# A change to a kernel

A Trainium2 kernel in Tile for eight cores. Each change is traced through the code before it is run; then its result is given, and at the end why.

## The inputs

From the reference program:

~~~python
kernel_name = 'mk_sandwich_d1_jaxref_r4_8dcafb'
~~~

The reference program's inputs, by name, type and shape, before any split over the cores:

~~~text
L0_attn_x: bfloat16 [2, 2048, 256]
L0_attn_norm_w: bfloat16 [256]
L0_attn_in_proj_w: bfloat16 [1024, 256]
L0_attn_conv_w: bfloat16 [512, 4]
L0_attn_conv_b: bfloat16 [512]
L0_attn_x_proj_w: bfloat16 [48, 512]
L0_attn_dt_proj_w: bfloat16 [512, 16]
L0_attn_dt_proj_b: bfloat16 [512]
L0_attn_A_log: bfloat16 [512, 16]
L0_attn_D: bfloat16 [512]
L0_attn_out_proj_w: bfloat16 [256, 512]
L0_ffn_w1_w: bfloat16 [1024, 256]
L0_ffn_w1_s: bfloat16 [1024]
L0_ffn_w2_w: bfloat16 [1024, 256]
L0_ffn_w2_s: bfloat16 [1024]
L0_ffn_h1_w: bfloat16 [1024, 1024]
L0_ffn_h1_s: bfloat16 [1024]
L0_ffn_h2_w: bfloat16 [1024, 1024]
L0_ffn_h2_s: bfloat16 [1024]
L0_ffn_w3_w: bfloat16 [256, 1024]
L0_ffn_w3_s: bfloat16 [256]
~~~

## The kernel

This version passes the check below.

~~~python
import numpy as np
from concourse import mybir
import concourse.bass as bass
F = mybir.dt.float32
B = mybir.dt.bfloat16
AF = mybir.ActivationFunctionType
OP = mybir.AluOpType
G = [list(range(8))]
ALL = ("core_a", "core_b", "hbm")
NCH = 4
W = 64
CT = 8 * W
def input_shard_spec():
    return {
        "L0_attn_A_log": (("core_b", "hbm"), None),
        "L0_ffn_w1_w": (ALL, None),
        "L0_ffn_w1_s": (ALL,),
        "L0_ffn_w2_w": (ALL, None),
        "L0_ffn_w2_s": (ALL,),
        "L0_ffn_h1_w": (ALL, None),
        "L0_ffn_h1_s": (ALL,),
        "L0_ffn_h2_w": (ALL, None),
        "L0_ffn_h2_s": (ALL,),
        "L0_ffn_w3_w": (None, ALL),
    }
def kernel(tc, ins, outs):
    nc = tc.nc
    ins = {k: v[tuple(slice(None) for _ in v.shape)] for k, v in ins.items()}
    x = ins["L0_attn_x"]
    out = outs[0]
    pid = nc.partition_id()
    bat = pid // 4
    prev = (pid + 7) % 8
    bc_dram = [nc.dram_tensor("bc_dram0", [32, 2, 8, W], B), nc.dram_tensor("bc_dram1", [32, 6, 8, W], B)]
    from contextlib import ExitStack
    with ExitStack() as st:
        cst = st.enter_context(tc.sbuf_pool(name="cst", bufs=1))
        psY = st.enter_context(tc.psum_pool(name="psY", bufs=2))
        psF = st.enter_context(tc.psum_pool(name="psF", bufs=2))
        psS = st.enter_context(tc.psum_pool(name="psS", bufs=1))
        psB = st.enter_context(tc.psum_pool(name="psB", bufs=1))
        sc = st.enter_context(tc.sbuf_pool(name="sc", bufs=3))
        st.enter_context(tc.manual_schedule())
        ff = st.enter_context(tc.sbuf_pool(name="ff", bufs=2))
        pre_cm = tc.sbuf_pool(name="pre", bufs=1)
        pre = pre_cm.__enter__()
        def ps1():
            return psB.tile([128, 512], F, name="sb")
        def ps1p():
            return psS.tile([128, 512], F, name="s1")
        def ps2():
            return psF.tile([128, 2, 512], F, name="f2")
        ident = cst.tile([128, 128], B, name="ident")
        nc.gpsimd.memset(ident[:], 1.0)
        nc.gpsimd.affine_select(out=ident[:], in_=ident[:], compare_op=OP.is_equal, fill=0.0, base=0,
                                pattern=[[-1, 128]], channel_multiplier=1)
        mhalf = cst.tile([128, 8], F, name="mhalf")
        nc.gpsimd.memset(mhalf[:], -0.5)
        wsrc = pre.tile([128, 512], B, name="wsrc")
        nc.vector.memset(wsrc[:], 0.0)
        ones = cst.tile([1, 512], B, name="ones")
        nc.vector.memset(ones[:], 1.0)
        xt = cst.tile([128, NCH, 256], B, name="xt")
        xh = pre.tile([6, 256], B, name="xh")
        xh2 = pre.tile([18, 256], B, name="xh2")
        wn = pre.tile([128, 8, 256], B, name="wn")
        cw = pre.tile([128, 4, 4], B, name="cw")
        def load_x(eng, b, c0, c1):
            xb = x[b].rearrange("(c r i) e -> i c r e", c=NCH, r=8)
            eng.dma_start(out=xt[b * W:(b + 1) * W, c0:c1, :].unsqueeze(2), in_=xb[:, c0:c1, bass.ds(pid, 1), :])
        def load_halo(eng, b, c):
            off = prev * W + (W - 3) if c == 0 else pid * W + (c * CT - 3)
            s = c * 2 + b if c == 0 else c * 2 + b - 2
            t = xh if c == 0 else xh2
            eng.dma_start(out=t[3 * s:3 * s + 3, :], in_=x[b, bass.ds(off, 3), :])
        nc.gpsimd.dma_start(out=cw[:], in_=ins["L0_attn_conv_w"].rearrange("(o p) k -> p o k", p=128))
        load_x(nc.sync, 0, 0, 1)
        load_x(nc.scalar, 1, 0, 1)
        nc.sync.dma_start(out=wn[:, 0:4, :], in_=ins["L0_attn_in_proj_w"][0:512, :].rearrange("(o p) i -> p o i", p=128))
        load_halo(nc.scalar, 0, 0)
        load_halo(nc.scalar, 1, 0)
        rows = pre.tile([6, 128], B, name="rows")
        nc.scalar.dma_start(out=rows[4:6, :], in_=ins["L0_attn_norm_w"].rearrange("(o p) -> o p", p=128))
        nc.scalar.dma_start(out=rows[0:4, :], in_=ins["L0_attn_D"].rearrange("(o p) -> o p", p=128))
        msk = pre.tile([6, 1], F, name="msk")
        mtab = np.ones((8, 6, 1), np.float32)
        mtab[0, 0:6] = 0.0
        mdr = nc.inline_tensor(mtab, name="mtab")
        nc.scalar.dma_start(out=msk[:], in_=mdr[bass.ds(pid, 1), :, :].rearrange("a p o -> (a p) o"))
        cb_row = pre.tile([1, 512], B, name="cb_row")
        nc.scalar.dma_start(out=cb_row[:], in_=ins["L0_attn_conv_b"].unsqueeze(0))
        act0 = pre.tile([1, 8], B, name="act0")
        nc.scalar.activation(out=act0[:], in_=ones[:, 0:8], func=AF.Silu)
        for k in range(16):
            p = ps2()
            nc.tensor.matmul(p[:, 0, :], lhsT=ident[:], rhs=wsrc[:], start=True, stop=True)
        xpn = pre.tile([48, 512], B, name="xpn")
        nc.sync.dma_start(out=xpn[:], in_=ins["L0_attn_x_proj_w"])
        dwn = pre.tile([128, 4, 16], B, name="dwn")
        nc.sync.dma_start(out=dwn[:], in_=ins["L0_attn_dt_proj_w"].rearrange("(o p) r -> p o r", p=128))
        db_row = pre.tile([1, 512], B, name="db_row")
        nc.sync.dma_start(out=db_row[:], in_=ins["L0_attn_dt_proj_b"].unsqueeze(0))
        al = pre.tile([128, 16], B, name="al")
        nc.sync.dma_start(out=al[:], in_=ins["L0_attn_A_log"])
        for b in range(2):
            load_x(nc.sync, b, 1, 4)
        nc.sync.dma_start(out=wn[:, 4:8, :], in_=ins["L0_attn_in_proj_w"][512:1024, :].rearrange("(o p) i -> p o i", p=128))
        for c in range(1, NCH):
            for b in range(2):
                load_halo(nc.sync, b, c)
        opn = pre.tile([128, 2, 512], B, name="opn")
        nc.sync.dma_start(out=opn[:], in_=ins["L0_attn_out_proj_w"].rearrange("(o p) d -> p o d", p=128))
        fs = pre.tile([6, 128], B, name="fs")
        for k, nm in enumerate(("w1_s", "w2_s", "h1_s", "h2_s")):
            nc.sync.dma_start(out=fs[k:k + 1, :], in_=ins["L0_ffn_" + nm].unsqueeze(0))
        nc.sync.dma_start(out=fs[4:6, :], in_=ins["L0_ffn_w3_s"].rearrange("(o p) -> o p", p=128))
        fw = pre.tile([128, 2, 256], B, name="fw")
        nc.sync.dma_start(out=fw[:, 0, :], in_=ins["L0_ffn_w1_w"])
        nc.sync.dma_start(out=fw[:, 1, :], in_=ins["L0_ffn_w2_w"])
        fh = pre.tile([128, 2, 1024], B, name="fh")
        nc.sync.dma_start(out=fh[:, 0, :], in_=ins["L0_ffn_h1_w"])
        nc.sync.dma_start(out=fh[:, 1, :], in_=ins["L0_ffn_h2_w"])
        f3 = pre.tile([128, 2, 128], B, name="f3")
        nc.sync.dma_start(out=f3[:], in_=ins["L0_ffn_w3_w"].rearrange("(o p) i -> p o i", p=128))
        A = cst.tile([128, 16], F, name="A")
        EPS1 = 1e-5
        EPS2 = 1.1920928955078125e-07
        bg = []
        busy = [False]
        now = [0.0]
        def spawn(it, front=False):
            bg.insert(0 if front else len(bg), [it, now[0]])
        def tick(dt):
            now[0] += dt
            for e in list(bg):
                while e[1] <= now[0]:
                    try:
                        e[1] = max(e[1], now[0] - 0.7) + next(e[0])
                    except StopIteration:
                        bg.remove(e)
                        break
        def drain(it):
            for _ in it:
                pass
        def exchange(dst, src, stream, lat=3.5, **kw):
            while busy[0]:
                yield 0.5
            busy[0] = True
            cm = tc.collective(replica_groups=G, shared_outs=[dst], sems=1, stream=stream)
            cc = cm.__enter__()
            n = cc.remote_dma_broadcast_einops(dst, src, remote_sem=cc.sems[0], **kw)
            yield lat
            cc.wait_inc(cc.sems[0], n, acquire=[dst])
            cm.__exit__(None, None, None)
            busy[0] = False
        ready = {}
        mv = pre.tile([128, 5, 2], F, name="mv")
        nc.gpsimd.memset(mv[:], 1.0)
        hT = pre.tile([128, 2, NCH, 2, W + 3], B, name="hT")
        r1 = cst.tile([128, 5], F, name="r1")
        xn = cst.tile([128, NCH, 256], B, name="xn")
        def stats(src, np_, col):
            s6 = ff.tile([128, 6], F, name="s6")
            nc.vector.bn_stats(out=s6[:np_, :], in_=src)
            nc.vector.bn_aggr(out=mv[:np_, col, :], in_=s6[:np_, :])
        rr = pre.tile([128, 5], F, name="rr")
        rt = pre.tile([128, 5], F, name="rt")
        def rms_rstd(c0, c1):
            nc.vector.tensor_scalar(out=rt[:, c0:c1], in0=mv[:, c0:c1, 1], scalar1=1.0 + EPS2, scalar2=EPS1 * EPS2,
                                    op0=OP.mult, op1=OP.add)
            nc.gpsimd.tensor_tensor(out=rr[:, c0:c1], in0=rt[:, c0:c1], in1=mhalf[:, c0:c1], op=OP.pow)
        def normed(src, np_, col):
            h = ff.tile([128, 256], B, name="hb")
            nc.vector.tensor_scalar(out=h[:np_, :], in0=src, scalar1=mv[:np_, col, 0:1], scalar2=rr[:np_, col:col + 1],
                                    op0=OP.subtract, op1=OP.mult)
            return h
        def tok_T(c, h):
            p = ps1()
            pb = p[:].bitcast(B)
            for kk in range(2):
                nc.tensor.transpose(pb[:, kk * 128:(kk + 1) * 128], h[:, kk * 128:(kk + 1) * 128], ident[:])
            yield 1.5
            nc.vector.tensor_copy(
                out=hT[:, :, c, :, 3:],
                in_=pb[:, 0:256].rearrange("p (k b i) -> p k b i", k=2, b=2))
        def halo_T(h, np_, c0, c1):
            p = ps1()
            pb = p[:].bitcast(B)
            for kk in range(2):
                nc.tensor.transpose(pb[:, kk * np_:(kk + 1) * np_], h[:np_, kk * 128:(kk + 1) * 128],
                                    ident[0:np_, 0:np_])
            yield 1.5
            nc.vector.tensor_copy(out=hT[:, :, c0:c1, :, 0:3].rearrange("p k c b t -> p k (c b) t"),
                                  in_=pb[:, 0:2 * np_].rearrange("p (k s t) -> p k s t", k=2, t=3))
        cols = cst.tile([128, 6], F, name="cols")
        dg = pre.tile([128, 4, 4, 128], B, name="dg")
        def mk_dg(o, eng):
            eng.tensor_tensor(
                out=dg[:, o, :, :], in0=ident[:].unsqueeze(1).to_broadcast([128, 4, 128]),
                in1=cw[:, o, :].unsqueeze(2).to_broadcast([128, 4, 128]), op=OP.mult)
        wT = pre.tile([128, 2, 2, 512], B, name="wT")
        def in_wT(h):
            p = ps2()
            for kk in range(2):
                pb = p[:, kk, :].bitcast(B)
                for o in range(4):
                    nc.tensor.transpose(pb[:, o * 128:(o + 1) * 128], wn[:, h * 4 + o, kk * 128:(kk + 1) * 128], ident[:])
            return p
        def in_wT_fin(h, p):
            nc.scalar.activation(out=wT[:, h, 0, :], in_=p[:, 0, :].bitcast(B)[:, 0:512], func=AF.Copy, scale=cols[:, 4:5])
            nc.vector.tensor_scalar(out=wT[:, h, 1, :], in0=p[:, 1, :].bitcast(B)[:, 0:512], scalar1=cols[:, 5:6],
                                    scalar2=None, op0=OP.mult)
        xpT = pre.tile([128, 4, 64], B, name="xpT")
        nc.gpsimd.memset(xpT[:], 0.0)
        dwT = pre.tile([16, 4, 128], B, name="dwT")
        uu = pre.tile([128, 4, NCH, 2, W + 3], B, name="uu")
        uc = cst.tile([128, 4, NCH, 128], B, name="uc")
        sz = cst.tile([128, 4, NCH, 128], B, name="sz")
        def hview(kk, c0, c1, t):
            return hT[:, kk, c0:c1, :, t:t + W].rearrange("p c b t -> p (c b) t")
        def u_mm(dst, o, c0, c1):
            for kk in range(2):
                nc.tensor.matmul(dst, lhsT=wT[:, 0, kk, o * 128:(o + 1) * 128],
                                 rhs=hT[:, kk, c0:c1, :, :].rearrange("p c b t -> p (c b t)"),
                                 start=(kk == 0), stop=(kk == 1))
        def conv_mm(dst, o, c0, c1):
            w = (c1 - c0) * 128
            nc.tensor.matmul(dst, lhsT=cb_row[:, o * 128:(o + 1) * 128], rhs=ones[:, :w], start=True, stop=False)
            for t in range(4):
                nc.tensor.matmul(dst, lhsT=dg[:, o, t, :],
                                 rhs=uu[:, o, c0:c1, :, t:t + W].rearrange("p c b t -> p (c b) t"),
                                 start=False, stop=(t == 3))
        def u_fin(p, q, c0, c1, eng):
            n = (c1 - c0) * 2 * (W + 3)
            f = eng.copy if eng is nc.scalar else eng.tensor_copy
            f(out=uu[:, 2 * q:2 * q + 2, c0:c1, :, :].rearrange("p o c b t -> p o (c b t)"), in_=p[:, :, :n])
        def x_mm(dst, c0, c1):
            for o in range(4):
                nc.tensor.matmul(dst, lhsT=xpT[:, o, :], rhs=uc[:, o, c0:c1, :].rearrange("p c n -> p (c n)"),
                                 start=(o == 0), stop=(o == 3))
        def dt_mm(dst, o, xdt, w):
            nc.tensor.matmul(dst, lhsT=dwT[:, o, :], rhs=xdt[:, :w], start=True, stop=False)
            nc.tensor.matmul(dst, lhsT=db_row[:, o * 128:(o + 1) * 128], rhs=ones[:, :w], start=False, stop=True)
        rA = [cst.tile([128, 8, 2, 1, W], B, name="rA0"), cst.tile([128, 8, 2, 3, W], B, name="rA1")]
        sA = [pre.tile([128, 8, 2, 1, W], B, name="sA0"), pre.tile([128, 8, 2, 3, W], B, name="sA1")]
        xbc = [pre.tile([64, 128], B, name="xbc0"), pre.tile([64, 384], B, name="xbc1")]
        xdts = [pre.tile([16, 128], B, name="xdt0"), pre.tile([16, 384], B, name="xdt1")]
        def send_bc(part, **kw):
            yield from exchange(bc_dram[part][:], xbc[part][32:64, :].rearrange("p (s i) -> p s i", i=W), "bc",
                                repeat="R n s i -> S n s R i", **kw)
        def send_dt(part):
            yield from exchange(rA[part][:].rearrange("p r q c i -> p r (q c i)"),
                                sA[part][:].rearrange("p r q c i -> p r (q c i)"), "a2a",
                                rearrange="R p S f -> S p R f")
        def fin_dt(part, v, o0, o1, eng):
            c0, c1 = (0, 1) if part == 0 else (1, 4)
            sv = sA[part][:].rearrange("p (b o) q c i -> p q o c b i", b=2)
            for o in range(o0, o1):
                ov = sv[:, 0, o, :, :, :]
                nc.scalar.activation(out=ov, in_=v[:, o - o0, :].rearrange("p (c b i) -> p c b i", b=2, i=W),
                                     func=AF.Softplus)
                eng.tensor_tensor(out=sv[:, 1, o, :, :, :], in0=ov,
                                  in1=uc[:, o, c0:c1, :].rearrange("p c (b i) -> p c b i", b=2), op=OP.mult)
        def startup():
            mk_dg(2, nc.gpsimd)
            stats(xt[:, 0, :], 128, 1)
            stats(xh[:, :], 6, 0)
            mk_dg(0, nc.vector)
            rms_rstd(0, 2)
            mk_dg(1, nc.vector)
            nc.vector.tensor_tensor(out=rr[0:6, 0:1], in0=rr[0:6, 0:1], in1=msk[:, :], op=OP.mult)
            mk_dg(3, nc.gpsimd)
            h0 = normed(xt[:, 0, :], 128, 1)
            hh0 = normed(xh[:, :], 6, 0)
            p = ps1()
            pb = p[:].bitcast(B)
            nc.tensor.transpose(pb[:, 0:6], rows[:, :], ident[0:6, 0:6])
            nc.vector.tensor_copy(out=cols[:], in_=pb[:, 0:6])
            pw = in_wT(0)
            in_wT_fin(0, pw)
            drain(tok_T(0, h0))
            drain(halo_T(hh0, 6, 0, 1))
            ps = [ps2(), ps2()]
            for o in range(4):
                u_mm(ps[o // 2][:, o % 2, 0:2 * (W + 3)], o, 0, 1)
            u_fin(ps[0], 0, 0, 1, nc.scalar)
            u_fin(ps[1], 1, 0, 1, nc.vector)
            p = ps1()
            pb = p[:].bitcast(B)
            for o in range(4):
                nc.tensor.transpose(pb[:, o * 48:(o + 1) * 48], xpn[:, o * 128:(o + 1) * 128], ident[0:48, 0:48])
            pv = pb[:, 0:192].rearrange("p (o n) -> p o n", o=4)
            nc.vector.tensor_copy(out=xpT[:, :, 0:16], in_=pv[:, :, 0:16])
            nc.vector.tensor_copy(out=xpT[:, :, 32:64], in_=pv[:, :, 16:48])
            p = ps1p()
            pb = p[:].bitcast(B)
            for o in range(4):
                nc.tensor.transpose(pb[0:16, o * 128:(o + 1) * 128], dwn[:, o, :], ident[:])
            nc.vector.tensor_copy(out=dwT[:].rearrange("p a b -> p (a b)"), in_=pb[0:16, 0:512])
            p = ps2()
            v = p[:, 0, :].rearrange("p (o n) -> p o n", o=4)
            for o in range(4):
                conv_mm(v[:, o, :], o, 0, 1)
            nc.scalar.activation(out=uc[:, :, 0, :], in_=v, func=AF.Silu)
            for c in range(1, NCH):
                stats(xt[:, c, :], 128, c + 1)
            stats(xh2[:, :], 18, 0)
            rms_rstd(0, 5)
            p = ps1()
            x_mm(p[0:64, 0:128], 0, 1)
            nc.vector.tensor_copy(out=xdts[0][:], in_=p[0:16, 0:128])
            nc.vector.tensor_copy(out=xbc[0][32:64, :], in_=p[32:64, 0:128])
            p = ps2()
            v = p[:, 0, :].rearrange("p (o n) -> p o n", o=4)
            for o in range(4):
                dt_mm(v[:, o, :], o, xdts[0], 128)
            hs_ = [normed(xt[:, c, :], 128, c + 1) for c in (1, 2)]
            fin_dt(0, v, 0, 4, nc.vector)
            drain(send_bc(0))
            drain(send_dt(0))
            drain(tok_T(1, hs_[0]))
            drain(tok_T(2, hs_[1]))
            drain(tok_T(3, normed(xt[:, 3, :], 128, 4)))
            drain(halo_T(normed(xh2[:, :], 18, 0), 18, 1, 4))
            nc.scalar.activation(out=A[:], in_=al[:], func=AF.Exp)
            nc.vector.tensor_scalar(out=A[:], in0=A[:], scalar1=-1.0, scalar2=None, op0=OP.mult)
        def pre1():
            w = 384
            n = 6 * (W + 3)
            ps = [ps2(), ps2()]
            for o in range(4):
                u_mm(ps[o // 2][:, o % 2, :n], o, 1, 4)
                yield 0.5
            u_fin(ps[0], 0, 1, 4, nc.scalar)
            u_fin(ps[1], 1, 1, 4, nc.vector)
            yield 1.4
            ps = [ps2(), ps2()]
            for o in range(4):
                conv_mm(ps[o // 2][:, o % 2, :w], o, 1, 4)
                yield 1.0
            pz = ps1()
            for kk in range(2):
                pb = pz[:].bitcast(B)
                for o in range(4):
                    nc.tensor.transpose(pb[:, kk * 512 + o * 128:kk * 512 + (o + 1) * 128],
                                        wn[:, 4 + o, kk * 128:(kk + 1) * 128], ident[:])
            for q in range(2):
                nc.scalar.activation(out=uc[:, 2 * q:2 * q + 2, 1:4, :].rearrange("p o c n -> p o (c n)"),
                                     in_=ps[q][:, :, :w], func=AF.Silu)
            yield 0.7
            pb = pz[:].bitcast(B)
            for kk in range(2):
                nc.vector.tensor_scalar(out=wT[:, 1, kk, :], in0=pb[:, kk * 512:(kk + 1) * 512],
                                        scalar1=cols[:, 4 + kk:5 + kk], scalar2=None, op0=OP.mult)
            yield 2.0
            p = ps1()
            x_mm(p[0:64, 0:w], 1, 4)
            ps = [ps2(), ps2()]
            for q in range(2):
                for o in range(2):
                    for kk in range(2):
                        nc.tensor.matmul(ps[q][:, o, :],
                                         lhsT=wT[:, 1, kk, (q * 2 + o) * 128:(q * 2 + o + 1) * 128],
                                         rhs=hview(kk, 0, 4, 3), start=(kk == 0), stop=(kk == 1))
            yield 0.7
            nc.vector.tensor_copy(out=xdts[1][:], in_=p[0:16, 0:w])
            nc.vector.tensor_copy(out=xbc[1][32:64, :], in_=p[32:64, 0:w])
            yield 0.7
            for q in range(2):
                nc.scalar.activation(out=sz[:, q * 2:q * 2 + 2, :, :].rearrange("p o c n -> p o (c n)"), in_=ps[q][:],
                                     func=AF.Silu)
            ps = [ps2(), ps2()]
            for o in range(4):
                dt_mm(ps[o // 2][:, o % 2, :w], o, xdts[1], w)
            yield from send_bc(1, lat=2.0)
            ready["bc1"] = True
            for q in range(2):
                fin_dt(1, ps[q][:, :, :w], q * 2, q * 2 + 2, nc.gpsimd)
            yield 3.0
            yield from send_dt(1)
            ready["pre"] = True
        opT = cst.tile([128, 4, 256], B, name="opT")
        ucd = cst.tile([128, 4, NCH, 128], B, name="ucd")
        def misc():
            p = ps1()
            pb = p[:].bitcast(B)
            for d in range(4):
                for o in range(2):
                    nc.tensor.transpose(pb[:, d * 256 + o * 128: d * 256 + (o + 1) * 128],
                                        opn[:, o, d * 128:(d + 1) * 128], ident[:])
            yield 0.7
            nc.scalar.copy(out=opT[:].rearrange("p a b -> p (a b)"), in_=pb[:, :])
            t = pre.tile([128, 4], F, name="t4")
            nc.vector.tensor_scalar(out=t[:], in0=mv[:, 1:5, 1], scalar1=EPS1, scalar2=None, op0=OP.add)
            nc.gpsimd.tensor_tensor(out=r1[:, 0:4], in0=t[:], in1=mhalf[:, 0:4], op=OP.pow)
            for o in range(4):
                yield 0.7
                nc.vector.scalar_tensor_tensor(out=ucd[:, o, :, :], in0=uc[:, o, :, :], scalar=cols[:, o:o + 1],
                                               in1=sz[:, o, :, :], op0=OP.mult, op1=OP.mult)
            for c in range(NCH):
                yield 0.7
                nc.vector.tensor_scalar(out=xn[:, c, :], in0=xt[:, c, :], scalar1=mv[:, c + 1, 0:1],
                                        scalar2=r1[:, c:c + 1], op0=OP.subtract, op1=OP.mult)
        fT = cst.tile([128, 22, 128], B, name="fT")
        wA = []
        def ffn_weights():
            fsc = cst.tile([128, 6], F, name="fsc")
            p = ps1()
            pb = p[:].bitcast(B)
            nc.tensor.transpose(pb[:, 0:6], fs[:, :], ident[0:6, 0:6])
            yield 1.4
            nc.vector.tensor_copy(out=fsc[:], in_=pb[:, 0:6])
            fd = pre.tile([128, 6, 128], B, name="fd")
            for k in range(6):
                nc.vector.tensor_scalar(out=fd[:, k, :], in0=ident[:], scalar1=fsc[:, k:k + 1], scalar2=None,
                                        op0=OP.mult)
            srcs = [(fw[:, 0, 0:128], 0), (fw[:, 0, 128:256], 0), (fw[:, 1, 0:128], 1), (fw[:, 1, 128:256], 1)]
            srcs += [(fh[:, 0, k * 128:(k + 1) * 128], 2) for k in range(8)]
            srcs += [(fh[:, 1, k * 128:(k + 1) * 128], 3) for k in range(8)]
            srcs += [(f3[:, 0, :], 4), (f3[:, 1, :], 5)]
            for g in range(0, 22, 4):
                p = ps1()
                m = min(4, 22 - g)
                for k in range(m):
                    s, d = srcs[g + k]
                    nc.tensor.matmul(p[:, k * 128:(k + 1) * 128], lhsT=s, rhs=fd[:, d, :], start=True, stop=True)
                yield 1.4
                nc.scalar.copy(out=fT[:, g:g + m, :].rearrange("p a b -> p (a b)"), in_=p[:, 0:m * 128])
        def ffn_gather():
            pre_cm.__exit__(None, None, None)
            late = st.enter_context(tc.sbuf_pool(name="late", bufs=1))
            for i, (lo, hi) in enumerate(((0, 4), (4, 12), (12, 20), (20, 22))):
                t = late.tile([128, 8, hi - lo, 128], B, name="wA%d" % i)
                wA.append(t)
            for i, (lo, hi) in enumerate(((0, 4), (4, 12), (12, 20), (20, 22))):
                yield from exchange(wA[i][:].rearrange("p r a b -> p r (a b)"),
                                    fT[:, lo:hi, :].rearrange("p a b -> p (a b)"), "w", repeat="R p f -> S p R f",
                                    lat=8.0 if hi - lo == 8 else 3.5)
                ready["w%d" % i] = True
        state = cst.tile([128, 16], F, name="state")
        nc.gpsimd.memset(state[:], 0.0)
        yr = [None] * NCH
        yps = [None] * NCH
        NG = NCH * 4
        bbt, cbt, dbt, hst = {}, {}, {}, {}
        dat, hct = {}, {}
        def loc(c):
            return (0, 0) if c == 0 else (1, c - 1)
        def load_bc(s):
            if s >= NG:
                return
            c, g = divmod(s, 4)
            part, k = loc(c)
            for d, q, nm in ((bbt, 0, "bb"), (cbt, 1, "cb")):
                t = sc.tile([128, 4, CT], B, name=nm)
                src = bc_dram[part][q * 16 + g * 4:q * 16 + g * 4 + 4, bass.ds(bat + 2 * k, 1), :, :]
                nc.sync.dma_start(out=t[:], in_=src.rearrange("n s r i -> n (s r i)").unsqueeze(0)
                                  .to_broadcast([128, 4, CT]))
                d[s] = t
        def rview(c, q):
            part, k = loc(c)
            return rA[part][:, :, q, k, :]
        def emit_exp(q):
            if q >= NG * 4:
                return
            c, n = divmod(q, 16)
            t = sc.tile([128, 8, W], F, name="da", bufs=14)
            nc.scalar.activation(out=t[:], in_=rview(c, 0), func=AF.Exp, scale=A[:, n:n + 1])
            dat[q] = t
        def on_pool(s):
            return s % 5 == 2
        def emit_db(s, k):
            if s >= NG:
                return
            c, g = divmod(s, 4)
            if k == 0:
                dbt[s] = sc.tile([128, 4, 8, W], B, name="db", bufs=2)
            bv = bbt[s][:].rearrange("p n (r i) -> p n r i", r=8)
            if on_pool(s):
                nc.gpsimd.tensor_tensor(out=dbt[s][:, k, :, :], in0=bv[:, k, :, :], in1=rview(c, 1), op=OP.mult)
            elif k == 1:
                nc.vector.tensor_tensor(out=dbt[s][:], in0=bv,
                                        in1=rview(c, 1).unsqueeze(1).to_broadcast([128, 4, 8, W]), op=OP.mult)
        def emit_scan(q):
            s, k = divmod(q, 4)
            c, g = divmod(s, 4)
            n = g * 4 + k
            if k == 0:
                hst[s] = sc.tile([128, 4, CT], B, name="hs", bufs=2)
            nc.vector.tensor_tensor_scan(
                out=hst[s][:, k, :], data0=dat.pop(q)[:].rearrange("p r i -> p (r i)"),
                data1=dbt[s][:, k, :, :].rearrange("p r i -> p (r i)"),
                initial=state[:, n:n + 1], op0=OP.mult, op1=OP.add)
        def emit_hc(q):
            s, k = divmod(q, 4)
            c, g = divmod(s, 4)
            t = sc.tile([128, CT], B, name="hc", bufs=6)
            nc.gpsimd.tensor_tensor(out=t[:], in0=hst[s][:, k, :], in1=cbt[s][:, k, :], op=OP.mult)
            hct[q] = t
            if k == 3 and c < NCH - 1:
                nc.gpsimd.tensor_copy(out=state[:, g * 4:g * 4 + 4], in_=hst[s][:, :, CT - 1])
        def emit_ysum(q):
            if q < 0:
                return
            c, n = divmod(q, 16)
            if n == 0:
                yps[c] = psY.tile([128, CT], F, name="yps")
            nc.tensor.matmul(yps[c][:], lhsT=ident[:], rhs=hct.pop(q)[:], start=(n == 0), stop=(n == 15))
            if n == 15:
                spawn(post(c), front=True)
        def rstd(src):
            s6 = ff.tile([128, 6], F, name="s6")
            m = ff.tile([128, 2], F, name="m2")
            nc.vector.bn_stats(out=s6[:], in_=src)
            nc.vector.bn_aggr(out=m[:], in_=s6[:])
            e = ff.tile([128, 1], F, name="e1")
            nc.vector.tensor_scalar(out=e[:], in0=m[:, 1:2], scalar1=EPS1, scalar2=None, op0=OP.add)
            r = ff.tile([128, 1], F, name="rs")
            nc.gpsimd.tensor_tensor(out=r[:], in0=e[:], in1=mhalf[:, 0:1], op=OP.pow)
            yield 2.1
            return m, r
        def post(c):
            yield 1.4
            ys = ff.tile([128, 8, W], B, name="ys")
            nc.scalar.copy(out=ys[:].rearrange("p r i -> p (r i)"), in_=yps[c][:])
            yield 1.0
            yrt = ff.tile([128, 8, W], B, name="yr")
            yield from exchange(yrt[:], ys[:], "y", rearrange="R p S f -> S p R f")
            yield 0.3
            while ready.get("half1") or "misc" not in ready:
                yield 0.7
            ready["half1"] = True
            g = ff.tile([128, 4, 2, W], B, name="g")
            nc.vector.tensor_tensor(out=g[:].rearrange("p o b i -> p b o i"),
                                    in0=yrt[:].rearrange("p (b o) i -> p b o i", b=2),
                                    in1=sz[:, :, c, :].rearrange("p o (b i) -> p b o i", b=2), op=OP.mult)
            po = ps1p()
            nc.tensor.matmul(po[:, :256], lhsT=ident[:], rhs=xn[:, c, :], start=True, stop=False)
            for o in range(4):
                nc.tensor.matmul(po[:, :256], lhsT=ucd[:, o, c, :], rhs=opT[:, o, :], start=False, stop=False)
            for o in range(4):
                nc.tensor.matmul(po[:, :256], lhsT=g[:, o, :, :].rearrange("p b i -> p (b i)"), rhs=opT[:, o, :],
                                 start=False, stop=(o == 3))
            yield 2.5
            m1, ra = yield from rstd(po[:, :256])
            x1 = ff.tile([128, 256], F, name="x1", bufs=4)
            nc.vector.scalar_tensor_tensor(out=x1[:], in0=po[:, :256], scalar=ra[:], in1=xt[:, c, :],
                                           op0=OP.mult, op1=OP.add)
            k1 = ff.tile([128, 1], F, name="k1", bufs=4)
            nc.vector.tensor_tensor(out=k1[:], in0=m1[:, 0:1], in1=ra[:], op=OP.mult)
            m, r = yield from rstd(x1[:])
            hb = ff.tile([128, 256], B, name="hb")
            nc.vector.tensor_scalar(out=hb[:], in0=x1[:], scalar1=m[:, 0:1], scalar2=r[:], op0=OP.subtract, op1=OP.mult)
            pt_ = ps1p()
            pb_ = pt_[:].bitcast(B)
            for kk in range(2):
                nc.tensor.transpose(pb_[:, kk * 128:(kk + 1) * 128], hb[:, kk * 128:(kk + 1) * 128], ident[:])
            yield 1.5
            hbT = ff.tile([128, 2, 128], B, name="hbT", bufs=4)
            nc.vector.tensor_copy(out=hbT[:].rearrange("p a b -> p (a b)"), in_=pb_[:, 0:256])
            ready["half1"] = False
            while ready.get("half2") or "w0" not in ready:
                yield 0.7
            ready["half2"] = True
            w12, wh1, wh2, w3 = wA
            p1 = psF.tile([128, 8, 128], F, name="f2")
            p2 = psF.tile([128, 8, 128], F, name="f2")
            for h, pp in ((0, p1), (2, p2)):
                for o in range(8):
                    for kk in range(2):
                        nc.tensor.matmul(pp[:, o, :], lhsT=w12[:, o, h + kk, :], rhs=hbT[:, kk, :], start=(kk == 0),
                                         stop=(kk == 1))
                yield 1.4
            a1 = ff.tile([128, 8, 128], B, name="a1")
            nc.scalar.activation(out=a1[:], in_=p1[:], func=AF.Silu)
            yield 3.0
            nc.vector.tensor_tensor(out=a1[:], in0=a1[:], in1=p2[:], op=OP.mult)
            prev_a = a1
            yield 1.4
            for wi, wgt in ((1, wh1), (2, wh2)):
                while "w%d" % wi not in ready:
                    yield 0.7
                ph = psF.tile([128, 8, 128], F, name="f2")
                for o in range(8):
                    for kk in range(8):
                        nc.tensor.matmul(ph[:, o, :], lhsT=wgt[:, o, kk, :], rhs=prev_a[:, kk, :],
                                         start=(kk == 0), stop=(kk == 7))
                    yield 0.7
                yield 0.7
                a2 = ff.tile([128, 8, 128], B, name="a2")
                nc.scalar.activation(out=a2[:], in_=ph[:], func=AF.Gelu)
                prev_a = a2
                yield 2.5
            while "w3" not in ready:
                yield 0.7
            pq = ps1()
            for kk in range(8):
                nc.tensor.matmul(pq[:, :256], lhsT=prev_a[:, kk, :], rhs=w3[:, kk, :, :].rearrange("p a b -> p (a b)"),
                                 start=(kk == 0), stop=(kk == 7))
            ready["half2"] = False
            yield 2.0
            m, r = yield from rstd(pq[:, :256])
            k2 = ff.tile([128, 1], F, name="k2")
            nc.vector.scalar_tensor_tensor(out=k2[:], in0=m[:, 0:1], scalar=r[:], in1=k1[:], op0=OP.mult, op1=OP.add)
            f = ff.tile([128, 256], F, name="fo")
            nc.vector.scalar_tensor_tensor(out=f[:], in0=pq[:, :256], scalar=r[:], in1=x1[:], op0=OP.mult, op1=OP.add)
            ob = ff.tile([128, 256], B, name="ob")
            nc.vector.tensor_scalar(out=ob[:], in0=f[:], scalar1=k2[:], scalar2=None, op0=OP.subtract)
            og = ff.tile([128, 8, 256], B, name="og")
            yield 0.7
            yield from exchange(og[:], ob[:], "o", repeat="R p f -> S p R f")
            for b in range(2):
                nc.sync.dma_start(
                    out=out[b, c * CT:(c + 1) * CT, :].rearrange("(r i) e -> i r e", r=8),
                    in_=og[b * W:(b + 1) * W, :, :])
        def background():
            yield from pre1()
            yield from misc()
            ready["misc"] = True
            while "fT" not in ready:
                yield 0.7
            yield from ffn_gather()
        def wprep():
            yield 6.0
            yield from ffn_weights()
            ready["fT"] = True
        startup()
        spawn(background())
        spawn(wprep())
        LAG = 3
        AHEAD = 10
        nl = ne = 0
        def need(key):
            while key not in ready:
                tick(0.7)
        for q in range(NG * 4):
            s, k = divmod(q, 4)
            while nl <= min(s + 2, NG - 1) and (nl < 4 or "bc1" in ready or nl <= s + 1):
                if nl >= 4:
                    need("bc1")
                load_bc(nl)
                nl += 1
            if q == 0:
                for i in range(4):
                    emit_exp(i)
                    emit_db(0, i)
                ne = 4
            if q >= 12:
                need("pre")
            for i in range(2):
                if ne < min(q + AHEAD, NG * 4) and (ne < 16 or "pre" in ready):
                    emit_exp(ne)
                    ne += 1
            tick(0.7)
            emit_scan(q)
            emit_hc(q)
            emit_db(s + 1, k)
            emit_ysum(q - LAG)
            tick(0.7)
        for q in range(NG * 4 - LAG, NG * 4):
            emit_ysum(q)
        while bg:
            tick(0.7)
~~~

## The check

Each version is built for the chip and then run in the instruction-level simulator with its race detector on. The run must end, and the outputs must be finite and agree with the reference within bounds. A version can fail by a data race, a semaphore race, a deadlock, NaN or inf, wrong values, a read of memory that it has not written, or a refusal by the build. The simulator fills memory that was never written with NaN and refuses most reads of bytes that still belong to an earlier tile. Tile gives a tile its slot at its first write; tiles of one tag take their slots in the order in which the code first writes them, while other ready work may be reordered; a deadlock over slots is found when the kernel is built.

## Change 1, to the kernel above

~~~diff
--- before.py
+++ after.py
@@ -142,17 +142,23 @@
         def drain(it):
             for _ in it:
                 pass
-        def exchange(dst, src, stream, lat=3.5, **kw):
+        def open_ex(dsts, stream):
             while busy[0]:
                 yield 0.5
             busy[0] = True
-            cm = tc.collective(replica_groups=G, shared_outs=[dst], sems=1, stream=stream)
-            cc = cm.__enter__()
-            n = cc.remote_dma_broadcast_einops(dst, src, remote_sem=cc.sems[0], **kw)
-            yield lat
-            cc.wait_inc(cc.sems[0], n, acquire=[dst])
+            cm = tc.collective(replica_groups=G, shared_outs=dsts, sems=len(dsts), stream=stream)
+            return cm, cm.__enter__()
+        def close_ex(ex, pairs, **kw):
+            cm, cc = ex
+            for sem, (dst, src) in zip(cc.sems, pairs):
+                n = cc.remote_dma_broadcast_einops(dst, src, remote_sem=sem, **kw)
+                cc.wait_inc(sem, n, acquire=[dst])
             cm.__exit__(None, None, None)
             busy[0] = False
+        def exchange(dst, src, stream, lat=3.5, **kw):
+            ex = yield from open_ex([dst], stream)
+            close_ex(ex, [(dst, src)], **kw)
+            yield lat
         ready = {}
         mv = pre.tile([128, 5, 2], F, name="mv")
         nc.gpsimd.memset(mv[:], 1.0)
@@ -372,12 +378,18 @@
             ps = [ps2(), ps2()]
             for o in range(4):
                 dt_mm(ps[o // 2][:, o % 2, :w], o, xdts[1], w)
-            yield from send_bc(1, lat=2.0)
+            exb = yield from open_ex([bc_dram[1][:]], "bc")
+            yield 0.7
+            close_ex(exb, [(bc_dram[1][:], xbc[1][32:64, :].rearrange("p (s i) -> p s i", i=W))],
+                     repeat="R n s i -> S n s R i")
             ready["bc1"] = True
+            exa = yield from open_ex([rA[1][:]], "a2a")
+            yield 1.4
             for q in range(2):
-                fin_dt(1, ps[q][:, :, :w], q * 2, q * 2 + 2, nc.gpsimd)
-            yield 3.0
-            yield from send_dt(1)
+                fin_dt(1, ps[q][:, :, :w], q * 2, q * 2 + 2, nc.vector)
+                yield 0.7
+            close_ex(exa, [(rA[1][:].rearrange("p r q c i -> p r (q c i)"),
+                            sA[1][:].rearrange("p r q c i -> p r (q c i)"))], rearrange="R p S f -> S p R f")
             ready["pre"] = True
         opT = cst.tile([128, 4, 256], B, name="opT")
         ucd = cst.tile([128, 4, NCH, 128], B, name="ucd")
@@ -432,10 +444,12 @@
             for i, (lo, hi) in enumerate(((0, 4), (4, 12), (12, 20), (20, 22))):
                 t = late.tile([128, 8, hi - lo, 128], B, name="wA%d" % i)
                 wA.append(t)
-            for i, (lo, hi) in enumerate(((0, 4), (4, 12), (12, 20), (20, 22))):
-                yield from exchange(wA[i][:].rearrange("p r a b -> p r (a b)"),
-                                    fT[:, lo:hi, :].rearrange("p a b -> p (a b)"), "w", repeat="R p f -> S p R f",
-                                    lat=8.0 if hi - lo == 8 else 3.5)
+            ex = yield from open_ex([w[:] for w in wA], "w")
+            close_ex(ex, [(wA[i][:].rearrange("p r a b -> p r (a b)"), fT[:, lo:hi, :].rearrange("p a b -> p (a b)"))
+                          for i, (lo, hi) in enumerate(((0, 4), (4, 12), (12, 20), (20, 22)))],
+                     repeat="R p f -> S p R f")
+            for i in range(4):
+                yield (5.0, 7.0, 7.0, 2.0)[i]
                 ready["w%d" % i] = True
         state = cst.tile([128, 16], F, name="state")
         nc.gpsimd.memset(state[:], 0.0)
@@ -520,12 +534,14 @@
             yield 2.1
             return m, r
         def post(c):
+            yrt = ff.tile([128, 8, W], B, name="yr")
+            ex = yield from open_ex([yrt[:]], "y")
             yield 1.4
             ys = ff.tile([128, 8, W], B, name="ys")
             nc.scalar.copy(out=ys[:].rearrange("p r i -> p (r i)"), in_=yps[c][:])
             yield 1.0
-            yrt = ff.tile([128, 8, W], B, name="yr")
-            yield from exchange(yrt[:], ys[:], "y", rearrange="R p S f -> S p R f")
+            close_ex(ex, [(yrt[:], ys[:])], rearrange="R p S f -> S p R f")
+            yield 3.5
             yield 0.3
             while ready.get("half1") or "misc" not in ready:
                 yield 0.7
@@ -600,15 +616,17 @@
             ready["half2"] = False
             yield 2.0
             m, r = yield from rstd(pq[:, :256])
+            og = ff.tile([128, 8, 256], B, name="og")
+            ex = yield from open_ex([og[:]], "o")
             k2 = ff.tile([128, 1], F, name="k2")
             nc.vector.scalar_tensor_tensor(out=k2[:], in0=m[:, 0:1], scalar=r[:], in1=k1[:], op0=OP.mult, op1=OP.add)
             f = ff.tile([128, 256], F, name="fo")
             nc.vector.scalar_tensor_tensor(out=f[:], in0=pq[:, :256], scalar=r[:], in1=x1[:], op0=OP.mult, op1=OP.add)
             ob = ff.tile([128, 256], B, name="ob")
             nc.vector.tensor_scalar(out=ob[:], in0=f[:], scalar1=k2[:], scalar2=None, op0=OP.subtract)
-            og = ff.tile([128, 8, 256], B, name="og")
             yield 0.7
-            yield from exchange(og[:], ob[:], "o", repeat="R p f -> S p R f")
+            close_ex(ex, [(og[:], ob[:])], repeat="R p f -> S p R f")
+            yield 3.5
             for b in range(2):
                 nc.sync.dma_start(
                     out=out[b, c * CT:(c + 1) * CT, :].rearrange("(r i) e -> i r e", r=8),
~~~

### Trace

1. Hunks, in order.
   - `exchange` is split into `open_ex` (waits on `busy[0]`, enters the collective, one semaphore per destination) and `close_ex` (broadcast plus `wait_inc` per pair, exit, clear `busy[0]`). `yield lat` moves after the close.
   - `pre1`: the `bc` and `a2a` exchanges are opened early and closed after the data is produced. `fin_dt` for part 1 moves from gpsimd to vector. The yields 2.0, 3.0 and 3.5 become 0.7, 1.4, 0.7 and 0.7.
   - `ffn_gather`: four collectives become one with four semaphores and destinations `wA`.
   - `post`: `yr` is created and opened before `ys`.
   - `post`: `og` is created and opened before `k2`, `f` and `ob`.

2. Can the helper hang in Python? `busy[0]` is set at open and cleared at close. Between the two, `pre1` and `post` only pass fixed yields; neither tests `ready` while holding it. `half1`, `half2`, `misc` and `w0` are awaited only after `close_ex`. `startup` drains with `busy[0]` false. No host loop spins for ever.

3. Four `w` semaphores: `zip(cc.sems, pairs)` gives each destination its own semaphore, and each `wait_inc(sem, n, acquire=[dst])` waits for the count of that broadcast. No count is shared inside the collective. How the builder places the wait is not printed; every core emits the same order send, wait, send, wait, so the ranks do not cross.

4. Are sources complete at each close? `xbc[1][32:64]` is copied before the `bc` open. All of `sA[1]` is written by the two `fin_dt` calls before the `a2a` close. `ys` and `ob` are written before theirs. `fin_dt` on vector reads SBUF `ov` and `uc` and writes SBUF; only the Softplus reads PSUM, on scalar. The operands are legal.

5. `yr` and `og` have two slots each. `post(2)` starts 32 scan steps after `post(0)`, about 44.8 time units, by which point `post(0)` has emitted its `g`. The `half2` order keeps `og` of chunk 0 well ahead of chunk 2. These are quiet.

6. Shortened yields move where `misc` lands relative to `wprep`. Both use `ps1()`, which is `psB.tile(..., name="sb")` with `bufs=1`: one slot. Does the interleaving still work? Ticks are 0.7 apart and `bg` holds background first, then wprep. An entry runs when `e[1] <= now[0]`, then gets `max(e[1], now-0.7)` plus its yield.

7. Background by hand:
   - 0.7: u_mm 0 and 1. 1.4: u_mm 2. 2.1: u_mm 3, `u_fin`, next due 3.4.
   - conv at ticks 3.5, 4.9, 5.6 and 7.0, leaving due 7.4.
   - tick 7.7: `pz` written, due 8.1. Tick 8.4: `wT`, due 10.1.
   - tick 10.5: x_mm into `sb`, due 10.8. Tick 11.2: copies, due 11.5.
   - tick 11.9: `sz`, dt_mm, open `bc`, due 12.2. Tick 12.6: close, `bc1`, open `a2a`, due 13.6.
   - tick 14.0: first `fin_dt`, due 14.3. Tick 14.7: second, due 15.0.
   - tick 15.4: close `a2a`, `ready["pre"]`, straight into `misc()`: `p = ps1()` and its eight transposes, due 15.7.
   - tick 16.1: `nc.scalar.copy(out=opT...)`.

8. wprep by hand: `yield 6.0` makes it due at 6.0.
   - tick 6.3: `fs` transpose into `sb`, due 7.4.
   - tick 7.7: `fsc` copy, `fd`, g=0 matmuls, due 8.8.
   - tick 9.1: copy g=0, matmul g=4, due 10.2.
   - tick 10.5: copy g=4, matmul g=8, due 11.6.
   - tick 11.9: copy g=8, matmul g=12, due 13.0.
   - tick 13.3: copy g=12, matmul g=16, due 14.4.
   - tick 14.7: copy g=16, matmul g=20, due 15.8.
   - tick 16.1: copy g=20, then `ready["fT"]`.

9. Code order around the end is therefore: g=20 matmuls into `sb` (14.7); `misc` transposes into `sb` (15.4); at 16.1 background goes first, so the scalar copy of `misc`'s tile, then the scalar copy of g=20's tile.
   With one slot, the `misc` transposes cannot start until g=20's tile is released, which needs `nc.scalar.copy(out=fT[:, g:g + m, :]...)`. That copy stands behind `nc.scalar.copy(out=opT...)` on the scalar engine, whose queue the Trainium skill's PSUM page calls strict FIFO. The `opT` copy needs the `misc` transposes. The circle is closed: PE transposes, g=20 copy, `opT` copy, PE transposes.

10. Could something break it? The body runs under `tc.manual_schedule()`, so the written order on scalar is taken as the issue order. Margins: due 15.0 against tick 15.4, and 15.7 and 15.8 both between 15.4 and 16.1; rounding in the 0.7 sums cannot move these. `post(0)` is spawned only at q=18, after `need("pre")` at q=12, so nothing is inserted earlier.

11. Did the old text have this circle? There `send_bc` ran at tick 11.9 with due 13.5, `fin_dt` at 14.0 with due 16.5, `send_dt` at 16.8 with due 20.0. `misc` took `sb` near 20.3, after the g=20 copy at 16.1. Earlier overlaps remain harmless: `pz` waits for the vector copy of `fs` and is itself read by vector one tick later, after that copy; x_mm at 10.5 waits for the scalar copy of g=4, and its own reader is on vector. Only `misc` pairs two readers on scalar in reversed order.

12. `ffn_gather` comes after `misc`, so the pool exit and the `wA` tiles play no part before the circle.

13. Weighing: the early opens and the merged collective look sound as printed. The single-slot `sb` ring, written in the order g=20 then `misc` but read on scalar in the order `misc` then g=20, is certain from the tick arithmetic and is met at the build's slot allocation. The forecast is a deadlock; the remaining doubt is whether the scheduler may hoist the g=20 copy.

Verdict before the run: it deadlocks (chance of passing: 10 in 100).

### Result

The version deadlocked.

~~~text
concourse.bass_interp.DeadlockException: Deadlock detected!
Tile sb_657 (needed by I-658, InstMatmult from kernel.py::401) is waiting for a slot of tag 'sb' (without tag= or offset=, a tile's tag is its name) of pool 'psB' (bufs=1); all of that tag's slots are held by sb_648.
Tile hc_714 (needed by I-715, InstTensorTensor from kernel.py::512) is waiting for a slot of tag 'hc' (without tag= or offset=, a tile's tag is its name) of pool 'sc' (bufs=6); all of that tag's slots are held by hc_616, hc_635, hc_652, hc_676, hc_692, hc_703.
Tile cb_747 (needed by I-748, InstDMACopy from kernel.py::471) is waiting for a slot of tag 'cb' (without tag= or offset=, a tile's tag is its name) of pool 'sc' (bufs=3); all of that tag's slots are held by cb_498, cb_626, cb_683.
If the tiles on a line above must be live at the same time, raise bufs= for their tag or give some of them another tag.
Core 0, ins I-659, InstMatmult from kernel.py::401 deadlocked waiting for instruction I-658, InstMatmult from kernel.py::401 to start in instruction I-659
Core 0, ins I-660, InstMatmult from kernel.py::401 deadlocked waiting for instruction I-659, InstMatmult from kernel.py::401 to start in instruction I-660
Core 0, ins I-662, InstMatmult from kernel.py::401 deadlocked waiting for instruction I-660, InstMatmult from kernels/tile_own_3
~~~

## Trying a fix

Step 9 found it. Line 401 is `misc`'s transpose, so sb_657 is its tile and sb_648 the g=20 tile in the one `sb` slot. Change 1's shorter waits put `misc` between that tile's write and copy. `misc` needs another free bank: `ps1p()`. The message's end is cut.

~~~diff
--- before.py
+++ after.py
@@ -395,5 +395,5 @@
         ucd = cst.tile([128, 4, NCH, 128], B, name="ucd")
         def misc():
-            p = ps1()
+            p = ps1p()
             pb = p[:].bitcast(B)
             for d in range(4):
~~~

The `s1` slot was last used for `dwT`, read on vector in `startup`, and `post` takes it only after `misc` is ready. The `opT` copy therefore no longer waits for the g=20 copy, and all pools still fill the same eight PSUM banks. What remains is a fault that the build never reached: the early opened `yr` and `og` collectives, or the four destinations of `w` in the reused `pre` space. Chance of passing: 72 in 100.

The patched version passed the check.

The run confirms that moving `misc`'s tile to `ps1p()` clears the deadlock; the patched version was not run on a chip. The patch cures the fault and gives up no part of the change: the early opens, short yields and merged `w` collective stay. The two risks named in the forecast raised nothing in the check. `ffn_weights` and the other `ps1()` users stay in `sb`, where their written order holds.

## Why change 1 failed

Under `tc.manual_schedule()`, when two tiles follow one another in a one-slot tag, no reader of the second may be written in front of a reader of the first on the same engine queue. Otherwise the second tile's reader stands in front of a reader that the slot's release needs. The one slot comes from `bufs=1` on `psB`, and the written order on the scalar queue from `tc.manual_schedule()`.

Before the change, the yields of 2.0, 3.0 and 3.5 in `pre1` kept `misc()` behind the last `fT` copy, so writes and readers had one order.

On a chip. The build stops while the instructions are being ordered, so no program exists and nothing reaches a chip.

The trace in hindsight. Steps 7 to 9 decided it, and their tick arithmetic recounts exactly.

Step 3 is false in "send, wait, send, wait": by default `wait_inc` executes nothing, so the collective makes four sends and none of its four `wait_inc` calls executes a wait; later accesses to each `acquire=` buffer wait.

Step 10's reading of `tc.manual_schedule()` and step 5's "well ahead" for `og` were guesses. The result settles step 13's doubt: the g=20 copy was not hoisted. The patched version keeps the early opens and the merged `w` collective, so neither fails this check. Step 11's old timing, 20.3 against 16.1, recounts correctly.

To carry over. When changed yields shift generators that share a one-slot tag, list by tick the order of tile writes and the order of their readers on each engine: under `tc.manual_schedule()` two readers on one queue must follow the order of the writes.
